# A change to a kernel

A Trainium2 kernel in Tile for eight cores. Each change is traced through the code before it is run; then its result is given, and at the end why.

## The inputs

From the reference program:

~~~python
kernel_name = 'mk_seq_preln_d1_jaxref_r8_28afbf'
~~~

The reference program's inputs, by name, type and shape, before any split over the cores:

~~~text
L0_attn_x: bfloat16 [8, 1024, 128]
L0_attn_w_wave: bfloat16 [128, 24]
L0_attn_b_wave: bfloat16 [24]
L0_attn_w_query: bfloat16 [128, 128]
L0_attn_b_query: bfloat16 [128]
L0_attn_key_weight: bfloat16 [16]
L0_attn_w_se1: bfloat16 [128, 32]
L0_attn_b_se1: bfloat16 [32]
L0_attn_w_se2: bfloat16 [32, 128]
L0_attn_b_se2: bfloat16 [128]
L0_attn_w_out: bfloat16 [128, 128]
L0_ffn_shared_w1: bfloat16 [512, 128]
L0_ffn_shared_w2: bfloat16 [128, 512]
L0_ffn_experts_w1: bfloat16 [8, 512, 128]
L0_ffn_experts_w2: bfloat16 [8, 128, 512]
L0_ffn_gate_w: bfloat16 [8, 128]
~~~

## The kernel

This version passes the check below. Lines that stand in the diff are not repeated here, as marked.

~~~python
import numpy as np
import ml_dtypes
import concourse.bass as bass
import concourse.tile as tile
from concourse import mybir
F32 = mybir.dt.float32
BF16 = mybir.dt.bfloat16
U16 = mybir.dt.uint16
I16 = mybir.dt.int16
OP = mybir.AluOpType
ACT = mybir.ActivationFunctionType
AX = mybir.AxisListType
NT = 8
NA = 17
NE = 8
DELTA = 2.0 ** -12
def input_shard_spec():
    return {"L0_attn_x": (("core_a", "core_b", "hbm"), None, None)}
def _consts():
    bf = ml_dtypes.bfloat16
    ident = np.eye(128, dtype=np.float32)
    center = ident - 1.0 / 128
    m = np.arange(128, dtype=np.float32)
    lk = np.zeros((128, 7, 2, 128), np.float32)
    for di in range(7):
        d = di - 3
        for ab in range(2):
            lk[0:6:2, di, ab, :] = m + ab
            lk[1:6:2, di, ab, :] = -1.0
            lk[6:9, di, ab, :] = 128.0 * d
            lk[9, di, ab, :] = -DELTA
            lk[10, di, ab, :] = 0.5 if ab == 0 else -0.5
    cb = np.concatenate([ident, center, lk.reshape(128, -1)], axis=1).astype(bf)
    p = np.arange(128, dtype=np.float32)[:, None]
    t = np.arange(8, dtype=np.float32)[None, :]
    rep = lambda v: np.broadcast_to(np.asarray(v, np.float32)[None, :], (128, len(v)))
    cf = np.concatenate([
        p + 128 * t,
        p,
        rep(np.arange(-16, 17)),
        rep(np.arange(17)),
        rep(np.arange(8)),
        rep([-0.5]),
        rep(np.arange(17) - 100.0),
        (np.arange(128)[:, None] % 16 == np.arange(16)[None, :]),
        (np.arange(128)[:, None] // 16 == np.arange(8)[None, :]),
        rep([1e-5]),
    ], axis=1).astype(np.float32)
    return cb, cf
def kernel(tc, ins, outs):
    nc = tc.nc
    out = outs[0]
    x_d = ins["L0_attn_x"]
    cb_np, cf_np = _consts()
    cb_d = nc.inline_tensor(cb_np, name="cbf")
    cf_d = nc.inline_tensor(cf_np, name="cff")
    from contextlib import ExitStack
    with ExitStack() as st:
        const = st.enter_context(tc.sbuf_pool(name="const", bufs=1))
        work = st.enter_context(tc.sbuf_pool(name="work", bufs=1))
        rot = st.enter_context(tc.sbuf_pool(name="rot", bufs=2))
        ps_v = st.enter_context(tc.psum_pool(name="ps_v", bufs=2))
        ps_o = st.enter_context(tc.psum_pool(name="ps_o", bufs=1))
        ps_h = st.enter_context(tc.psum_pool(name="ps_h", bufs=4))
# ... lines 65 to 87 stand in the diff
        l_idx = cf[:, 0:8]
        l_loc = cf[:, 8:9]
        sgrid = cf[:, 9:42]
        agrid = cf[:, 42:59]
        eidx = cf[:, 59:67]
        nhalf = cf[:, 67:68]
# ... lines 94 to 112 stand in the diff
        w2v = ins["L0_ffn_experts_w2"].rearrange("e d h -> d e h")
        nc.sync.dma_start(out=w1n[:, 32:36, :], in_=ins["L0_ffn_shared_w1"].rearrange("(c p) d -> p c d", p=128))
        nc.sync.dma_start(out=w2n[:, 8, :], in_=ins["L0_ffn_shared_w2"][:, :])
        nc.sync.dma_start(out=w1n[:, 0:16, :], in_=w1v[:, 0:16, :])
# ... lines 117 to 134 stand in the diff
            L = 128 * (2 * w + 1)
            zpad = (L - 160 - 32 * a) // 2
            bufs = []
            for i in range(1):
                h = const.tile([128, 2, L], BF16, name=f"H{a}_{i}")
                if zpad > 0:
                    nc.gpsimd.memset(h[:, :, 0:zpad], 0.0)
# ... lines 142 to 282 stand in the diff
        t = work.tile(ST, F32, name="t")
        e = work.tile(ST, BF16, name="e")
        ne = work.tile(ST, BF16, name="ne")
        wt = const.tile(ST, BF16, name="wt")
        zsum = work.tile(SG, F32, name="zsum")
        zw = work.tile(SG, F32, name="zw")
        def table_exp(hh):
            eng = nc.vector if hh == 0 else nc.gpsimd
            q4 = slice(4 * hh, 4 * hh + 4)
            eng.tensor_tensor(out=t[:, q4], in0=ac[:, q4].unsqueeze(2).to_broadcast(S4), in1=g[:, q4].unsqueeze(3).to_broadcast(S4), op=OP.mult)
            eng.tensor_tensor(out=t[:, q4], in0=t[:, q4], in1=mx[:, q4].unsqueeze(3).to_broadcast(S4), op=OP.subtract)
            nc.scalar.activation(e[:, q4], t[:, q4], ACT.Exp)
        def table_norm(hh):
            eng = nc.vector if hh == 0 else nc.gpsimd
            q4 = slice(4 * hh, 4 * hh + 4)
            nc.vector.tensor_tensor(out=ne[:, q4], in0=e[:, q4], in1=cnt[:, q4].unsqueeze(2).to_broadcast(S4), op=OP.mult)
            nc.vector.tensor_reduce(out=zsum[:, q4], in_=ne[:, q4], axis=AX.X, op=OP.add)
            nc.vector.tensor_tensor(out=ne[:, q4], in0=ne[:, q4], in1=env[:, q4].unsqueeze(2).to_broadcast(S4), op=OP.mult)
            nc.vector.tensor_reduce(out=zw[:, q4], in_=ne[:, q4], axis=AX.X, op=OP.add)
            eng.tensor_tensor(out=e[:, q4], in0=e[:, q4], in1=env[:, q4].unsqueeze(2).to_broadcast(S4), op=OP.mult)
            nc.vector.scalar_tensor_tensor(out=zw[:, q4], in0=zsum[:, q4], scalar=1e-8, in1=zw[:, q4], op0=OP.mult, op1=OP.add)
            nc.vector.reciprocal(zw[:, q4], zw[:, q4])
            nc.vector.tensor_tensor(out=wt[:, q4], in0=e[:, q4], in1=zw[:, q4].unsqueeze(3).to_broadcast(S4), op=OP.mult)
        w1T = const.tile([128, 36, 128], BF16, name="w1T")
        w2T = const.tile([128, 36, 128], BF16, name="w2T")
        gwT = const.tile([128, 8], BF16, name="gwT")
        def moe_weights():
            pg = ps_h.tile([128, 8], BF16, name="pg", tag="h")
            nc.tensor.transpose(pg[:], gw[:], ident[0:8, 0:8])
            nc.scalar.copy(gwT[:], pg[:])
            for b0 in (32, 0, 8, 16, 24):
                nb = 4 if b0 == 32 else 8
                for src, dst in ((w1n, w1T), (w2n, w2T)):
                    pw = ps_h.tile([128, 8, 128], BF16, name="pw", tag="h")
                    for k in range(nb):
                        b = b0 + k
                        blk = src[:, b, :] if src is w1n else src[:, b // 4, 128 * (b % 4):128 * (b % 4) + 128]
# ... lines 320 to 362 stand in the diff
            for a0 in range(0, NA, 4):
                na = min(4, NA - a0)
                for a in range(a0, a0 + na):
                    hits(P, a)
                for j in range(2):
                    T = 2 * P + j
                    pv = ps_v.tile([128, 4, 128], F32, name="pv")
                    for a in range(a0, a0 + na):
                        bufs, w, zpad = HB[a]
                        H = bufs[0]
                        da = [d for d in range(-w, w + 1) if 0 <= T + d < NT]
                        for d in da:
                            nc.tensor.matmul(pv[:, a - a0, :], H[:, j, (w - d) * 128:(w - d) * 128 + 128], xn[:, T + d, :],
                                             start=(d == da[0]), stop=(d == da[-1]))
                    pd = rot.tile([128, 4, 128], BF16, name="pd", bufs=10)
                    nc.vector.tensor_tensor(out=pd[:, 0:na, :].rearrange("p a (h d) -> p a h d", h=8),
                                            in0=pv[:, 0:na, :].rearrange("p a (h d) -> p a h d", h=8),
                                            in1=wt[:, T, :, a0:a0 + na].rearrange("p h a -> p a h").unsqueeze(3).to_broadcast([128, na, 8, 16]), op=OP.mult)
                    pds.append((j, a0, na, pd))
            for j in range(2):
                for (jj, a0, na, pd) in pds:
                    if jj == j:
                        for a in range(a0, a0 + na):
                            nc.tensor.matmul(po[:, j, :], pd[:, a - a0, :], ident, start=(a == 0), stop=(a == NA - 1))
            nc.scalar.copy(og[P // 2][:, 2 * (P % 2):2 * (P % 2) + 2, :], po[:])
        ST2 = {}
        def post(G):
            ogf = og[G][:].rearrange("p t l -> p (t l)")
            pz1 = ps_h.tile([32, 512], F32, name="pz1", tag="h")
            nc.tensor.matmul(pz1[:], wse1[:], ogf, start=True, stop=True)
            s1 = rot.tile([32, 512], BF16, name="s1")
            nc.scalar.activation(s1[:], pz1[:], ACT.Silu, bias=bsef[0:32, 0:1])
            pz2 = ps_h.tile([128, 512], F32, name="pz2", tag="h")
            nc.tensor.matmul(pz2[:], wse2[:], s1[:], start=True, stop=True)
            s2 = rot.tile([128, 512], BF16, name="s2")
            nc.scalar.activation(s2[:], pz2[:], ACT.Tanh, bias=bsef[:, 1:2], scale=0.5)
            gt = rot.tile([128, 512], BF16, name="gt")
            nc.vector.scalar_tensor_tensor(out=gt[:], in0=s2[:], scalar=1.0, in1=ogf, op0=OP.add, op1=OP.mult)
            pw_o = ps_h.tile([128, 4, 128], F32, name="pw_o", tag="h")
            for i in range(4):
                nc.tensor.matmul(pw_o[:, i, :], gt[:, i::4], wout[:], start=True, stop=True)
            so = rot.tile([128, 4, 128], F32, name="so", bufs=2)
            nc.scalar.activation(so[:], pw_o[:], ACT.Silu, scale=0.5)
            x2 = work.tile([128, 4, 128], F32, name=f"x2{G}")
            nc.vector.tensor_tensor(out=x2[:], in0=so[:], in1=xr[:, G], op=OP.add)
            st2 = work.tile([128, 4, 6], F32, name=f"st2{G}")
            mv2 = work.tile([128, 4, 2], F32, name=f"mv2{G}")
            rstd2 = work.tile([128, 4], F32, name=f"rstd2{G}")
            for i in range(4):
                nc.vector.bn_stats(out=st2[:, i, :], in_=x2[:, i, :])
            for i in range(4):
                nc.vector.bn_aggr(out=mv2[:, i, :], in_=st2[:, i, :])
            nc.gpsimd.tensor_scalar(out=rstd2[:], in0=mv2[:, :, 1], scalar1=1e-5, scalar2=None, op0=OP.add)
            nc.gpsimd.tensor_tensor(out=rstd2[:], in0=rstd2[:], in1=nhalf.to_broadcast([128, 4]), op=OP.pow)
            xn2 = rot.tile([128, 4, 128], BF16, name="xn2")
            for i in range(4):
                nc.vector.tensor_scalar(out=xn2[:, i, :], in0=x2[:, i, :], scalar1=mv2[:, i, 0:1], scalar2=rstd2[:, i:i + 1],
                                        op0=OP.subtract, op1=OP.mult)
            px2 = ps_h.tile([128, 4, 128], BF16, name="px2", tag="h")
            for i in range(4):
                nc.tensor.transpose(px2[:, i, :], xn2[:, i, :], ident)
            xT2 = rot.tile([128, 512], BF16, name="xT2")
            nc.scalar.copy(xT2[:], px2[:].rearrange("p t l -> p (t l)"))
            pl = ps_h.tile([128, 4, 8], F32, name="pl", tag="h")
            for i in range(4):
                nc.tensor.matmul(pl[:, i, :], xT2[:, 128 * i:128 * i + 128], gwT[:], start=True, stop=True)
            lg = work.tile([128, 4, 8], F32, name=f"lg{G}")
            nc.vector.tensor_copy(lg[:], pl[:])
            top = work.tile([128, 4, 8], F32, name=f"top{G}")
            tix = work.tile([128, 4, 8], U16, name=f"tix{G}")
            for i in range(4):
                nc.vector.max(out=top[:, i, :], in_=lg[:, i, :])
                nc.vector.max_index(out=tix[:, i, :], in_max=top[:, i, :], in_values=lg[:, i, :])
            tif = work.tile([128, 4, 2], F32, name=f"tif{G}")
            nc.vector.tensor_copy(tif[:], tix[:, :, 0:2])
            gd = work.tile([128, 4], F32, name=f"gd{G}")
            nc.vector.tensor_tensor(out=gd[:], in0=top[:, :, 0], in1=top[:, :, 1], op=OP.subtract)
            g2 = work.tile([128, 4, 2], F32, name=f"g2{G}")
            nc.scalar.activation(gd[:], gd[:], ACT.Tanh, scale=0.5)
            nc.vector.tensor_scalar(out=g2[:, :, 0], in0=gd[:], scalar1=0.5, scalar2=0.5, op0=OP.mult, op1=OP.add)
            nc.vector.tensor_scalar(out=g2[:, :, 1], in0=gd[:], scalar1=-0.5, scalar2=0.5, op0=OP.mult, op1=OP.add)
            gates = work.tile([128, 4, 8], F32, name=f"gates{G}")
            gtmp = work.tile([128, 4, 8], F32, name=f"gtmp{G}")
            S8 = [128, 4, 8]
            for k, dst in ((0, gates), (1, gtmp)):
                nc.vector.tensor_tensor(out=dst[:], in0=eidx.unsqueeze(1).to_broadcast(S8), in1=tif[:, :, k:k + 1].to_broadcast(S8), op=OP.is_equal)
                nc.vector.tensor_tensor(out=dst[:], in0=dst[:], in1=g2[:, :, k:k + 1].to_broadcast(S8), op=OP.mult)
            nc.vector.tensor_tensor(out=gates[:], in0=gates[:], in1=gtmp[:], op=OP.add)
            acc = work.tile([128, 4, 128], F32, name=f"acc{G}")
            ob = const.tile([128, 4, 128], BF16, name=f"ob{G}")
            ST2[G] = (x2, xT2, gates, acc, ob)
        def experts(G, exs):
            x2, xT2, gates, acc, ob = ST2[G]
            for ex in exs:
                hs = rot.tile([128, 4, 512], BF16, name="hs", bufs=3)
                for c in range(4):
                    ph = ps_h.tile([128, 512], F32, name="ph", tag="h")
                    nc.tensor.matmul(ph[:], w1T[:, 4 * ex + c, :], xT2[:], start=True, stop=True)
                    nc.scalar.activation(hs[:, c, :], ph[:], ACT.Silu)
                py = ps_y.tile([128, 4, 128], F32, name="py", tag="py")
                for i in range(4):
                    for c in range(4):
                        nc.tensor.matmul(py[:, i, :], hs[:, c, 128 * i:128 * i + 128], w2T[:, 4 * ex + c, :], start=(c == 0), stop=(c == 3))
                if ex == 8:
                    nc.vector.tensor_tensor(out=acc[:], in0=py[:], in1=x2[:], op=OP.add)
                else:
                    dst = ob if ex == 7 else acc
                    for i in range(4):
                        nc.vector.scalar_tensor_tensor(out=dst[:, i, :], in0=py[:, i, :], scalar=gates[:, i, ex:ex + 1], in1=acc[:, i, :],
                                                       op0=OP.mult, op1=OP.add)
        every = [w1n[:, 0:32, :].rearrange("p (r k) d -> p r (k d)", r=8), w2n[:, 0:8, :]]
        def send(G):
            ob = ST2[G][4]
            with tc.collective(replica_groups=[list(range(8))], shared_outs=[every[G]], sems=1) as cc:
                (recv,) = cc.sems
                cc.remote_dma_broadcast_einops(every[G], ob[:].rearrange("p t d -> p (t d)"), remote_sem=recv, repeat="R p f -> S p R f")
                cc.wait_inc(recv, 16, acquire=[every[G]])
# ... lines 480 to 498 stand in the diff
        post(1)
        experts(0, [2, 3, 4, 5, 6, 7])
        send(0)
        experts(1, [8, 0, 1, 2, 3, 4, 5, 6, 7])
        send(1)
~~~

## The check

Each version is built for the chip and then run in the instruction-level simulator with its race detector on. The run must end, and the outputs must be finite and agree with the reference within bounds. A version can fail by a data race, a semaphore race, a deadlock, NaN or inf, wrong values, a read of memory that it has not written, or a refusal by the build. The simulator fills memory that was never written with NaN and refuses most reads of bytes that still belong to an earlier tile. Tile gives a tile its slot at its first write; tiles of one tag take their slots in the order in which the code first writes them, while other ready work may be reordered; a deadlock over slots is found when the kernel is built.

## Change 1, to the kernel above

~~~diff
--- before.py
+++ after.py
@@ -65,23 +65,23 @@
         ps_y = st.enter_context(tc.psum_pool(name="ps_y", bufs=1))
         xs = const.tile([128, NT, 128], BF16, name="xs")
         x_v = x_d[0].rearrange("(t p) d -> p t d", p=128)
+        cb1 = const.tile([128, 256], BF16, name="cb1")
         nc.sync.dma_start(out=xs[:, 0:4, :], in_=x_v[:, 0:4, :])
+        nc.scalar.dma_start(out=cb1[:], in_=cb_d[:, 0:256])
         nc.sync.dma_start(out=xs[:, 4:8, :], in_=x_v[:, 4:8, :])
+        wcat = const.tile([128, 152], BF16, name="wcat")
+        nc.scalar.dma_start(out=wcat[:, 24:152], in_=ins["L0_attn_w_query"][:, :])
+        nc.gpsimd.dma_start(out=wcat[:, 0:24], in_=ins["L0_attn_w_wave"][:, :])
+        bcat = const.tile([128, 40], BF16, name="bcat")
+        nc.gpsimd.dma_start(out=bcat[:, 0:24], in_=ins["L0_attn_b_wave"][:].partition_broadcast(128))
         NCF = cf_np.shape[1]
-        cb1 = const.tile([128, 256], BF16, name="cb1")
-        nc.scalar.dma_start(out=cb1[:], in_=cb_d[:, 0:256])
-        wcat = const.tile([128, 152], BF16, name="wcat")
-        nc.scalar.dma_start(out=wcat[:, 0:24], in_=ins["L0_attn_w_wave"][:, :])
-        nc.scalar.dma_start(out=wcat[:, 24:152], in_=ins["L0_attn_w_query"][:, :])
-        bcat = const.tile([128, 40], BF16, name="bcat")
-        bq = const.tile([128, 1], BF16, name="bq")
-        nc.gpsimd.dma_start(out=bcat[:, 0:24], in_=ins["L0_attn_b_wave"][:].partition_broadcast(128))
         cf = const.tile([128, NCF], F32, name="cf")
         nc.sync.dma_start(out=cf[:], in_=cf_d[:, :])
-        nc.gpsimd.dma_start(out=bq[:], in_=ins["L0_attn_b_query"][:].unsqueeze(1))
-        nc.gpsimd.dma_start(out=bcat[:, 24:40], in_=ins["L0_attn_key_weight"][:].partition_broadcast(128))
         cb2 = const.tile([12, 7 * 2 * 128], BF16, name="cb2")
         nc.sync.dma_start(out=cb2[:], in_=cb_d[0:12, 256:256 + 7 * 2 * 128])
+        bq = const.tile([128, 1], BF16, name="bq")
+        nc.sync.dma_start(out=bq[:], in_=ins["L0_attn_b_query"][:].unsqueeze(1))
+        nc.sync.dma_start(out=bcat[:, 24:40], in_=ins["L0_attn_key_weight"][:].partition_broadcast(128))
         ident = cb1[:, 0:128]
         center = cb1[:, 128:256]
         lk = cb2[:].rearrange("k (d a m) -> k d a m", d=7, a=2)
@@ -94,19 +94,6 @@
         agm = cf[:, 68:85]
         kmask = cf[:, 85:101]
         hmask = cf[:, 101:109]
-        eps = cf[:, 109:110]
-        wse1 = const.tile([128, 32], BF16, name="wse1")
-        nc.sync.dma_start(out=wse1[:], in_=ins["L0_attn_w_se1"][:, :])
-        wse2 = const.tile([32, 128], BF16, name="wse2")
-        nc.scalar.dma_start(out=wse2[:], in_=ins["L0_attn_w_se2"][:, :])
-        bse1 = const.tile([32, 1], BF16, name="bse1")
-        bse2 = const.tile([128, 1], BF16, name="bse2")
-        nc.sync.dma_start(out=bse1[:], in_=ins["L0_attn_b_se1"][:].unsqueeze(1))
-        nc.scalar.dma_start(out=bse2[:], in_=ins["L0_attn_b_se2"][:].unsqueeze(1))
-        wout = const.tile([128, 128], BF16, name="wout")
-        nc.sync.dma_start(out=wout[:], in_=ins["L0_attn_w_out"][:, :])
-        gw = const.tile([8, 128], BF16, name="gw")
-        nc.scalar.dma_start(out=gw[:], in_=ins["L0_ffn_gate_w"][:, :])
         w1n = const.tile([128, 36, 128], BF16, name="w1n")
         w2n = const.tile([128, 9, 512], BF16, name="w2n")
         w1v = ins["L0_ffn_experts_w1"].rearrange("e (c p) d -> p (e c) d", p=128)
@@ -117,18 +104,25 @@
         nc.sync.dma_start(out=w2n[:, 0:4, :], in_=w2v[:, 0:4, :])
         nc.sync.dma_start(out=w1n[:, 16:32, :], in_=w1v[:, 16:32, :])
         nc.sync.dma_start(out=w2n[:, 4:8, :], in_=w2v[:, 4:8, :])
+        wse1 = const.tile([128, 32], BF16, name="wse1")
+        nc.sync.dma_start(out=wse1[:], in_=ins["L0_attn_w_se1"][:, :])
+        wse2 = const.tile([32, 128], BF16, name="wse2")
+        nc.sync.dma_start(out=wse2[:], in_=ins["L0_attn_w_se2"][:, :])
+        bse1 = const.tile([32, 1], BF16, name="bse1")
+        bse2 = const.tile([128, 1], BF16, name="bse2")
+        nc.sync.dma_start(out=bse1[:], in_=ins["L0_attn_b_se1"][:].unsqueeze(1))
+        nc.sync.dma_start(out=bse2[:], in_=ins["L0_attn_b_se2"][:].unsqueeze(1))
+        wout = const.tile([128, 128], BF16, name="wout")
+        nc.sync.dma_start(out=wout[:], in_=ins["L0_attn_w_out"][:, :])
+        gw = const.tile([8, 128], BF16, name="gw")
+        nc.sync.dma_start(out=gw[:], in_=ins["L0_ffn_gate_w"][:, :])
         xr = const.tile([128, 2, 4, 128], BF16, name="xr")
         nc.sync.dma_start(out=xr[:], in_=x_d[0].rearrange("(g p i) d -> p g i d", g=2, i=4))
         bcf = const.tile([128, 24], F32, name="bcf")
-        nc.gpsimd.tensor_copy(bcf[:], bcat[:, 0:24])
         bqf = const.tile([128, 1], F32, name="bqf")
-        nc.gpsimd.tensor_copy(bqf[:], bq[:])
         keys = const.tile([128, 8], F32, name="keys")
         kcol = const.tile([128, 17], F32, name="kcol")
-        nc.gpsimd.tensor_tensor(out=kcol[:, 0:16], in0=bcat[:, 24:40], in1=kmask, op=OP.mult)
         bsef = const.tile([128, 2], F32, name="bsef")
-        nc.gpsimd.tensor_copy(bsef[0:32, 0:1], bse1[:])
-        nc.gpsimd.tensor_scalar(out=bsef[:, 1:2], in0=bse2[:], scalar1=0.5, scalar2=None, op0=OP.mult)
         HB = []
         for a in range(NA):
             w = 1 if a < 8 else (2 if a < 16 else 3)
@@ -142,141 +136,199 @@
                     nc.gpsimd.memset(h[:, :, L - zpad:L], 0.0)
                 bufs.append(h)
             HB.append((bufs, w, zpad))
-        warm = const.tile([128, 1], F32, name="warm")
-        nc.vector.memset(warm[:], 0.0)
-        nc.scalar.activation(warm[:], warm[:], ACT.Sqrt)
+        PC = {}
+        def codes(P, js=(0, 1)):
+            dmax = 3 if P < 3 else 1
+            dmin = -3 if P > 0 else -1
+            if P not in PC:
+                c0 = 112 if dmax == 3 else (3 - dmax) * 128
+                c1 = 784 if dmin == -3 else (3 - dmin) * 128 + 128
+                PC[P] = (rot.tile([128, 2, 2, 896], I16, name="AB", bufs=2), rot.tile([128, 2, 896], BF16, name="C", bufs=2),
+                         rot.tile([128, 2, 160], BF16, name="C0", bufs=2), c0, c1)
+            AB = PC[P][0]
+            for j in js:
+                for ab in range(2):
+                    parts = [[d for d in (3, 2, 1, 0) if d <= dmax], [d for d in (-1, -2, -3) if d >= dmin]]
+                    for dl in parts:
+                        pu = ps_h.tile([128, 512], F32, name="pu", tag="h")
+                        o = 0
+                        first = None
+                        for d in dl:
+                            l0, l1 = (112, 128) if d == 3 else ((0, 16) if d == -3 else (0, 128))
+                            if first is None:
+                                first = (3 - d) * 128 + l0
+                            nc.tensor.matmul(pu[:, o:o + l1 - l0], lk[0:11, d + 3, ab, :], rows[0:11, 2 * P + j, l0:l1], start=True, stop=True)
+                            o += l1 - l0
+                        nc.scalar.copy(AB[:, j, ab, first:first + o], pu[:, 0:o])
+        def products(P):
+            AB, C, C0, c0, c1 = PC[P]
+            nc.vector.tensor_tensor(out=C[:, :, c0:c1], in0=AB[:, :, 0, c0:c1], in1=AB[:, :, 1, c0:c1], op=OP.mult)
+            nc.vector.tensor_tensor(out=C0[:], in0=AB[:, :, 0, 368:528], in1=AB[:, :, 1, 368:528], op=OP.add)
+        def hits(P, a):
+            _, C, C0, c0, c1 = PC[P]
+            bufs, w, zpad = HB[a]
+            H = bufs[0]
+            b0 = (3 - w) * 128
+            lo = max(b0 + zpad, c0)
+            hi = min(b0 + zpad + 160 + 32 * a, c1)
+            if a == 0:
+                nc.vector.tensor_scalar(out=H[:, :, 368 - b0:528 - b0], in0=C0[:], scalar1=0.0, scalar2=None, op0=OP.is_equal)
+            else:
+                nc.vector.tensor_scalar(out=H[:, :, lo - b0:hi - b0], in0=C[:, :, lo:hi], scalar1=float(a * a), scalar2=None, op0=OP.is_equal)
         px = ps_h.tile([128, NT, 128], BF16, name="px", tag="h")
         xT = const.tile([128, NT, 128], BF16, name="xT")
-        for hh in range(2):
+        warm = const.tile([128, 2], F32, name="warm")
+        whi = const.tile([128, 152], BF16, name="whi")
+        wlo = const.tile([128, 152], BF16, name="wlo")
+        stats = work.tile([128, NT, 6], F32, name="stats")
+        mv = work.tile([128, NT, 2], F32, name="mv")
+        rstd = work.tile([128, NT], F32, name="rstd")
+        xn = const.tile([128, NT, 128], BF16, name="xn")
+        rhl = work.tile([128, 2, NT], BF16, name="rhl")
+        rb = work.tile([128, NT * 128], F32, name="rb")
+        zT = work.tile([128, NT * 128], F32, name="zT")
+        SW = [128, NT, 24]
+        zw_ = work.tile(SW, F32, name="zw_")
+        th = work.tile([128, NT, 3, 8], F32, name="th")
+        s3 = work.tile([128, NT, 3], F32, name="s3")
+        fr = work.tile([128, NT], F32, name="fr")
+        lp = work.tile([128, NT], F32, name="lp")
+        lpg = work.tile([128, NT], F32, name="lpg")
+        dec = work.tile([128, NT], F32, name="dec")
+        rd = work.tile([128, NT], F32, name="rd")
+        rq = work.tile([128, NT, 2], F32, name="rq")
+        sp = work.tile([128, NT, 12], BF16, name="sp")
+        r1 = work.tile([128, NT, 2], F32, name="r1")
+        r2 = work.tile([128, NT, 2], F32, name="r2")
+        rows = work.tile([12, NT, 128], BF16, name="rows")
+        def transpose_x(hh):
             for i in range(4 * hh, 4 * hh + 4):
                 nc.tensor.transpose(px[:, i, :], xs[:, i, :], ident)
             nc.scalar.copy(xT[:, 4 * hh:4 * hh + 4, :], px[:, 4 * hh:4 * hh + 4, :])
-        pc = ps_h.tile([128, 152], F32, name="pc", tag="h")
-        nc.tensor.matmul(pc[:], center, wcat[:], start=True, stop=True)
-        whi = const.tile([128, 152], BF16, name="whi")
-        nc.scalar.copy(whi[:], pc[:])
-        wlo = const.tile([128, 152], BF16, name="wlo")
-        nc.vector.tensor_tensor(out=wlo[:], in0=pc[:], in1=whi[:], op=OP.subtract)
-        stats = work.tile([128, NT, 6], F32, name="stats")
-        mv = work.tile([128, NT, 2], F32, name="mv")
-        rstd = work.tile([128, NT], F32, name="rstd")
-        for i in range(NT):
-            nc.vector.bn_stats(out=stats[:, i, :], in_=xs[:, i, :])
-        for i in range(NT):
-            nc.vector.bn_aggr(out=mv[:, i, :], in_=stats[:, i, :])
-        nc.scalar.activation(rstd[:], mv[:, :, 1], ACT.Sqrt, bias=eps)
-        nc.vector.reciprocal(rstd[:], rstd[:])
-        pzw = ps_y.tile([128, NT, 24], F32, name="pzw", tag="py")
-        for i in range(NT):
-            nc.tensor.matmul(pzw[:, i, :], xT[:, i, :], whi[:, 0:24], start=True, stop=False)
-            nc.tensor.matmul(pzw[:, i, :], xT[:, i, :], wlo[:, 0:24], start=False, stop=True)
-        SW = [128, NT, 24]
-        zw_ = work.tile(SW, F32, name="zw_")
-        nc.vector.tensor_tensor(out=zw_[:], in0=pzw[:], in1=rstd[:].unsqueeze(2).to_broadcast(SW), op=OP.mult)
-        nc.vector.tensor_tensor(out=zw_[:], in0=zw_[:], in1=bcf[:].unsqueeze(1).to_broadcast(SW), op=OP.add)
-        nc.scalar.activation(zw_[:], zw_[:], ACT.Silu)
-        th = work.tile([128, NT, 3, 8], F32, name="th")
-        zw4 = zw_[:].rearrange("p t (k h) -> p t k h", k=3)
-        nc.scalar.activation(th[:, :, 0:3:2, :], zw4[:, :, 0:3:2, :], ACT.Tanh, scale=0.5)
-        nc.scalar.activation(th[:, :, 1, :], zw4[:, :, 1, :], ACT.Tanh)
-        s3 = work.tile([128, NT, 3], F32, name="s3")
-        nc.vector.tensor_reduce(out=s3[:], in_=th[:], axis=AX.X, op=OP.add)
-        fr = work.tile([128, NT], F32, name="fr")
-        nc.vector.tensor_scalar(out=fr[:], in0=s3[:, :, 0], scalar1=7.5 / 8, scalar2=8.5, op0=OP.mult, op1=OP.add)
-        lp = work.tile([128, NT], F32, name="lp")
-        nc.vector.tensor_scalar(out=lp[:], in0=s3[:, :, 1], scalar1=2.0, scalar2=l_loc, op0=OP.mult, op1=OP.add)
-        rq = work.tile([128, NT, 2], F32, name="rq")
-        nc.vector.reciprocal(rq[:, :, 0], fr[:])
-        nc.vector.tensor_tensor(out=rq[:, :, 1], in0=lp[:], in1=rq[:, :, 0], op=OP.mult)
-        sp = work.tile([128, NT, 12], BF16, name="sp")
-        nc.gpsimd.memset(sp[:, :, 10:12], 1.0)
-        r1 = work.tile([128, NT, 2], F32, name="r1")
-        r2 = work.tile([128, NT, 2], F32, name="r2")
-        nc.vector.tensor_copy(sp[:, :, 0:2], rq[:])
-        nc.vector.tensor_tensor(out=r1[:], in0=rq[:], in1=sp[:, :, 0:2], op=OP.subtract)
-        nc.gpsimd.tensor_copy(sp[:, :, 6:10:3], sp[:, :, 0:1].to_broadcast([128, NT, 2]))
-        nc.vector.tensor_copy(sp[:, :, 2:4], r1[:])
-        nc.vector.tensor_tensor(out=r2[:], in0=r1[:], in1=sp[:, :, 2:4], op=OP.subtract)
-        nc.vector.tensor_copy(sp[:, :, 4:6], r2[:])
-        nc.vector.tensor_copy(sp[:, :, 8], r2[:, :, 0])
-        nc.vector.tensor_copy(sp[:, :, 7], r1[:, :, 0])
-        rows = work.tile([12, NT, 128], BF16, name="rows")
-        pr = ps_h.tile([12, NT, 128], BF16, name="pr", tag="h")
-        for hh in range(2):
-            for i in range(4 * hh, 4 * hh + 4):
+        def normalize(tiles):
+            for i in tiles:
+                nc.vector.tensor_scalar(out=xn[:, i, :], in0=xs[:, i, :], scalar1=mv[:, i, 0:1], scalar2=rstd[:, i:i + 1],
+                                        op0=OP.subtract, op1=OP.mult)
+        order = {mybir.EngineType.PE, mybir.EngineType.Activation, mybir.EngineType.DVE}
+        with tc.manual_schedule(engines=order):
+            nc.vector.memset(warm[:, 0:1], 0.0)
+            nc.vector.memset(warm[:, 1:2], 1e-5)
+            eps = warm[:, 1:2]
+            nc.gpsimd.tensor_copy(bcf[:], bcat[:, 0:24])
+            nc.gpsimd.memset(sp[:, :, 10:12], 1.0)
+            nc.scalar.activation(warm[:, 0:1], warm[:, 0:1], ACT.Sqrt)
+            transpose_x(0)
+            pc = ps_h.tile([128, 152], F32, name="pc", tag="h")
+            nc.tensor.matmul(pc[:], center, wcat[:], start=True, stop=True)
+            nc.scalar.copy(whi[:], pc[:])
+            transpose_x(1)
+            for i in range(NT):
+                nc.vector.bn_stats(out=stats[:, i, :], in_=xs[:, i, :])
+            for i in range(NT):
+                nc.vector.bn_aggr(out=mv[:, i, :], in_=stats[:, i, :])
+            nc.vector.tensor_tensor(out=wlo[:], in0=pc[:], in1=whi[:], op=OP.subtract)
+            nc.scalar.activation(rstd[:], mv[:, :, 1], ACT.Sqrt, bias=eps)
+            nc.vector.reciprocal(rstd[:], rstd[:])
+            nc.vector.tensor_copy(rhl[:, 0], rstd[:])
+            pzw = ps_y.tile([128, NT, 24], F32, name="pzw", tag="py")
+            for i in range(NT):
+                nc.tensor.matmul(pzw[:, i, :], xT[:, i, :], whi[:, 0:24], start=True, stop=False)
+                nc.tensor.matmul(pzw[:, i, :], xT[:, i, :], wlo[:, 0:24], start=False, stop=True)
+            nc.vector.tensor_tensor(out=zw_[:], in0=pzw[:], in1=rstd[:].unsqueeze(2).to_broadcast(SW), op=OP.mult)
+            nc.vector.tensor_tensor(out=rhl[:, 1], in0=rstd[:], in1=rhl[:, 0], op=OP.subtract)
+            nc.vector.tensor_tensor(out=zw_[:], in0=zw_[:], in1=bcf[:].unsqueeze(1).to_broadcast(SW), op=OP.add)
+            nc.scalar.activation(zw_[:], zw_[:], ACT.Silu)
+            zw4 = zw_[:].rearrange("p t (k h) -> p t k h", k=3)
+            nc.scalar.activation(th[:, :, 0:3:2, :], zw4[:, :, 0:3:2, :], ACT.Tanh, scale=0.5)
+            nc.scalar.activation(th[:, :, 1, :], zw4[:, :, 1, :], ACT.Tanh)
+            normalize(range(0, 4))
+            pzs = []
+            for hh in range(2):
+                prb = ps_h.tile([128, 512], F32, name="prb", tag="h")
+                for i in range(4):
+                    for k in range(2):
+                        nc.tensor.matmul(prb[:, 128 * i:128 * i + 128], rhl[:, k, 4 * hh + i:4 * hh + i + 1].to_broadcast([128, 128]), ident,
+                                         start=(k == 0), stop=(k == 1))
+                nc.scalar.copy(rb[:, 512 * hh:512 * hh + 512], prb[:])
+                pz = ps_v.tile([128, 512], F32, name="pz", tag="pv")
+                xh = xT[:, 4 * hh:4 * hh + 4, :].rearrange("p t l -> p (t l)")
+                nc.tensor.matmul(pz[:], whi[:, 24:152], xh, start=True, stop=False)
+                nc.tensor.matmul(pz[:], wlo[:, 24:152], xh, start=False, stop=True)
+                pzs.append(pz)
+            nc.vector.tensor_reduce(out=s3[:], in_=th[:], axis=AX.X, op=OP.add)
+            nc.vector.tensor_scalar(out=fr[:], in0=s3[:, :, 0], scalar1=7.5 / 8, scalar2=8.5, op0=OP.mult, op1=OP.add)
+            nc.vector.tensor_scalar(out=lp[:], in0=s3[:, :, 1], scalar1=2.0, scalar2=l_loc, op0=OP.mult, op1=OP.add)
+            nc.vector.reciprocal(rq[:, :, 0], fr[:])
+            nc.vector.scalar_tensor_tensor(out=lpg[:], in0=s3[:, :, 1], scalar=2.0, in1=l_idx, op0=OP.mult, op1=OP.add)
+            nc.vector.tensor_tensor(out=rq[:, :, 1], in0=lp[:], in1=rq[:, :, 0], op=OP.mult)
+            nc.vector.tensor_scalar(out=dec[:], in0=s3[:, :, 2], scalar1=4.75 / 8, scalar2=5.25, op0=OP.mult, op1=OP.add)
+            nc.vector.tensor_copy(sp[:, :, 0:2], rq[:])
+            nc.vector.tensor_scalar(out=dec[:], in0=dec[:], scalar1=0.1, scalar2=None, op0=OP.max)
+            nc.vector.tensor_tensor(out=r1[:], in0=rq[:], in1=sp[:, :, 0:2], op=OP.subtract)
+            nc.vector.reciprocal(rd[:], dec[:])
+            nc.vector.tensor_copy(sp[:, :, 2:4], r1[:])
+            nc.vector.tensor_copy(sp[:, :, 6:10:3], sp[:, :, 0:1].to_broadcast([128, NT, 2]))
+            nc.vector.tensor_tensor(out=r2[:], in0=r1[:], in1=sp[:, :, 2:4], op=OP.subtract)
+            nc.vector.tensor_copy(sp[:, :, 7], r1[:, :, 0])
+            nc.vector.tensor_copy(sp[:, :, 4:6], r2[:])
+            nc.vector.tensor_copy(sp[:, :, 8], r2[:, :, 0])
+            nc.vector.scalar_tensor_tensor(out=rd[:], in0=rd[:], scalar=-1.0, in1=fr[:], op0=OP.mult, op1=OP.mult)
+            pr = ps_h.tile([12, NT, 128], BF16, name="pr", tag="h")
+            for i in range(NT):
                 nc.tensor.transpose(pr[:, i, :], sp[:, i, :], ident)
-            nc.scalar.copy(rows[:, 4 * hh:4 * hh + 4, :], pr[:, 4 * hh:4 * hh + 4, :])
-        xn = const.tile([128, NT, 128], BF16, name="xn")
-        for i in range(NT):
-            nc.gpsimd.tensor_scalar(out=xn[:, i, :], in0=xs[:, i, :], scalar1=mv[:, i, 0:1], scalar2=rstd[:, i:i + 1],
-                                    op0=OP.subtract, op1=OP.mult)
-        rhl = work.tile([128, 2, NT], BF16, name="rhl")
-        nc.vector.tensor_copy(rhl[:, 0], rstd[:])
-        nc.vector.tensor_tensor(out=rhl[:, 1], in0=rstd[:], in1=rhl[:, 0], op=OP.subtract)
-        rb = work.tile([128, NT * 128], F32, name="rb")
-        zT = work.tile([128, NT * 128], F32, name="zT")
-        pq = ps_y.tile([128, NT, 8], F32, name="pq", tag="py")
-        nc.vector.tensor_reduce(out=kcol[:, 16:17], in_=kcol[:, 0:16], axis=AX.X, op=OP.add)
-        nc.vector.tensor_scalar(out=keys[:], in0=hmask, scalar1=kcol[:, 16:17], scalar2=None, op0=OP.mult)
-        for hh in range(2):
-            cs = slice(512 * hh, 512 * hh + 512)
-            prb = ps_h.tile([128, 512], F32, name="prb", tag="h")
-            for i in range(4):
-                for k in range(2):
-                    nc.tensor.matmul(prb[:, 128 * i:128 * i + 128], rhl[:, k, 4 * hh + i:4 * hh + i + 1].to_broadcast([128, 128]), ident,
-                                     start=(k == 0), stop=(k == 1))
-            nc.scalar.copy(rb[:, cs], prb[:])
-            pz = ps_h.tile([128, 512], F32, name="pz", tag="h")
-            xh = xT[:, 4 * hh:4 * hh + 4, :].rearrange("p t l -> p (t l)")
-            nc.tensor.matmul(pz[:], whi[:, 24:152], xh, start=True, stop=False)
-            nc.tensor.matmul(pz[:], wlo[:, 24:152], xh, start=False, stop=True)
-            nc.vector.tensor_tensor(out=zT[:, cs], in0=pz[:], in1=rb[:, cs], op=OP.mult)
-            nc.scalar.activation(zT[:, cs], zT[:, cs], ACT.Silu, bias=bqf[:])
-            for i in range(4 * hh, 4 * hh + 4):
+            SH = [128, NT, 33]
+            pos = work.tile(SH, F32, name="pos")
+            nc.gpsimd.tensor_tensor(out=pos[:], in0=sgrid.unsqueeze(1).to_broadcast(SH), in1=fr[:].unsqueeze(2).to_broadcast(SH), op=OP.mult)
+            nc.gpsimd.tensor_tensor(out=pos[:], in0=pos[:], in1=lpg[:].unsqueeze(2).to_broadcast(SH), op=OP.add)
+            SA = [128, NT, NA]
+            enx = work.tile(SA, F32, name="enx")
+            nc.gpsimd.tensor_tensor(out=enx[:], in0=agrid.unsqueeze(1).to_broadcast(SA), in1=rd[:].unsqueeze(2).to_broadcast(SA), op=OP.mult)
+            nc.gpsimd.tensor_copy(bqf[:], bq[:])
+            nc.gpsimd.tensor_tensor(out=kcol[:, 0:16], in0=bcat[:, 24:40], in1=kmask, op=OP.mult)
+            for hh in range(2):
+                cs = slice(512 * hh, 512 * hh + 512)
+                nc.vector.tensor_tensor(out=zT[:, cs], in0=pzs[hh][:], in1=rb[:, cs], op=OP.mult)
+            nc.scalar.copy(rows[:, 0:2, :], pr[:, 0:2, :])
+            for hh in range(2):
+                cs = slice(512 * hh, 512 * hh + 512)
+                nc.scalar.activation(zT[:, cs], zT[:, cs], ACT.Silu, bias=bqf[:])
+            codes(0, (0,))
+            nc.vector.tensor_reduce(out=kcol[:, 16:17], in_=kcol[:, 0:16], axis=AX.X, op=OP.add)
+            nc.vector.tensor_scalar(out=keys[:], in0=hmask, scalar1=kcol[:, 16:17], scalar2=None, op0=OP.mult)
+            v1 = work.tile(SH, F32, name="v1")
+            nc.vector.tensor_scalar(out=v1[:], in0=pos[:], scalar1=-DELTA, scalar2=None, op0=OP.is_ge)
+            vld = work.tile(SH, F32, name="vld")
+            nc.vector.scalar_tensor_tensor(out=vld[:], in0=pos[:], scalar=1024.0 - DELTA, in1=v1[:], op0=OP.is_lt, op1=OP.mult)
+            cnt = work.tile(SA, BF16, name="cnt")
+            nc.vector.tensor_copy(cnt[:, :, 0:1], vld[:, :, 16:17])
+            nc.vector.tensor_tensor(out=cnt[:, :, 1:17], in0=vld[:, :, 17:33], in1=vld[:, :, 0:16][:, :, ::-1], op=OP.add)
+            ok = work.tile(SA, F32, name="ok")
+            nc.vector.tensor_scalar(out=ok[:], in0=cnt[:], scalar1=0.0, scalar2=None, op0=OP.is_gt)
+            am = work.tile(SA, F32, name="am")
+            am2 = work.tile(SA, F32, name="am2")
+            amx = work.tile([128, NT, 2], F32, name="amx")
+            nc.vector.tensor_tensor(out=am[:], in0=ok[:], in1=agrid.unsqueeze(1).to_broadcast(SA), op=OP.mult)
+            nc.vector.tensor_tensor(out=am2[:], in0=ok[:], in1=agm.unsqueeze(1).to_broadcast(SA), op=OP.mult)
+            nc.vector.tensor_reduce(out=amx[:, :, 1], in_=am[:], axis=AX.X, op=OP.max)
+            nc.vector.tensor_reduce(out=amx[:, :, 0], in_=am2[:], axis=AX.X, op=OP.min)
+            normalize(range(4, 5))
+            nc.vector.tensor_scalar(out=amx[:, :, 0], in0=amx[:, :, 0], scalar1=100.0, scalar2=None, op0=OP.add)
+            ac = work.tile(SA, F32, name="ac")
+            nc.vector.tensor_tensor(out=ac[:], in0=agrid.unsqueeze(1).to_broadcast(SA), in1=amx[:, :, 0:1].to_broadcast(SA), op=OP.max)
+            nc.vector.tensor_tensor(out=ac[:], in0=ac[:], in1=amx[:, :, 1:2].to_broadcast(SA), op=OP.min)
+            SG = [128, NT, 8]
+            pq = ps_y.tile([128, NT, 8], F32, name="pq", tag="py")
+            g = work.tile(SG, F32, name="g")
+            for i in range(NT):
                 nc.tensor.matmul(pq[:, i, :], zT[:, 128 * i:128 * i + 128], keys[:], start=True, stop=True)
-        lpg = work.tile([128, NT], F32, name="lpg")
-        nc.vector.scalar_tensor_tensor(out=lpg[:], in0=s3[:, :, 1], scalar=2.0, in1=l_idx, op0=OP.mult, op1=OP.add)
-        dec = work.tile([128, NT], F32, name="dec")
-        nc.vector.tensor_scalar(out=dec[:], in0=s3[:, :, 2], scalar1=4.75 / 8, scalar2=5.25, op0=OP.mult, op1=OP.add)
-        SH = [128, NT, 33]
-        pos = work.tile(SH, F32, name="pos")
-        nc.gpsimd.tensor_tensor(out=pos[:], in0=sgrid.unsqueeze(1).to_broadcast(SH), in1=fr[:].unsqueeze(2).to_broadcast(SH), op=OP.mult)
-        nc.gpsimd.tensor_tensor(out=pos[:], in0=pos[:], in1=lpg[:].unsqueeze(2).to_broadcast(SH), op=OP.add)
-        v1 = work.tile(SH, F32, name="v1")
-        nc.vector.tensor_scalar(out=v1[:], in0=pos[:], scalar1=-DELTA, scalar2=None, op0=OP.is_ge)
-        vld = work.tile(SH, F32, name="vld")
-        nc.vector.scalar_tensor_tensor(out=vld[:], in0=pos[:], scalar=1024.0 - DELTA, in1=v1[:], op0=OP.is_lt, op1=OP.mult)
-        SA = [128, NT, NA]
-        cnt = work.tile(SA, BF16, name="cnt")
-        nc.vector.tensor_copy(cnt[:, :, 0:1], vld[:, :, 16:17])
-        nc.vector.tensor_tensor(out=cnt[:, :, 1:17], in0=vld[:, :, 17:33], in1=vld[:, :, 0:16][:, :, ::-1], op=OP.add)
-        ok = work.tile(SA, F32, name="ok")
-        nc.vector.tensor_scalar(out=ok[:], in0=cnt[:], scalar1=0.0, scalar2=None, op0=OP.is_gt)
-        am = work.tile(SA, F32, name="am")
-        am2 = work.tile(SA, F32, name="am2")
-        nc.gpsimd.tensor_tensor(out=am[:], in0=ok[:], in1=agrid.unsqueeze(1).to_broadcast(SA), op=OP.mult)
-        amx = work.tile([128, NT, 2], F32, name="amx")
-        nc.gpsimd.tensor_tensor(out=am2[:], in0=ok[:], in1=agm.unsqueeze(1).to_broadcast(SA), op=OP.mult)
-        nc.vector.tensor_reduce(out=amx[:, :, 1], in_=am[:], axis=AX.X, op=OP.max)
-        nc.vector.tensor_reduce(out=amx[:, :, 0], in_=am2[:], axis=AX.X, op=OP.min)
-        nc.vector.tensor_scalar(out=amx[:, :, 0], in0=amx[:, :, 0], scalar1=100.0, scalar2=None, op0=OP.add)
-        ac = work.tile(SA, F32, name="ac")
-        nc.vector.tensor_tensor(out=ac[:], in0=agrid.unsqueeze(1).to_broadcast(SA), in1=amx[:, :, 0:1].to_broadcast(SA), op=OP.max)
-        nc.vector.tensor_tensor(out=ac[:], in0=ac[:], in1=amx[:, :, 1:2].to_broadcast(SA), op=OP.min)
-        rd = work.tile([128, NT], F32, name="rd")
-        nc.vector.tensor_scalar(out=dec[:], in0=dec[:], scalar1=0.1, scalar2=None, op0=OP.max)
-        nc.vector.reciprocal(rd[:], dec[:])
-        nc.vector.scalar_tensor_tensor(out=rd[:], in0=rd[:], scalar=-1.0, in1=fr[:], op0=OP.mult, op1=OP.mult)
-        enx = work.tile(SA, F32, name="enx")
-        nc.gpsimd.tensor_tensor(out=enx[:], in0=agrid.unsqueeze(1).to_broadcast(SA), in1=rd[:].unsqueeze(2).to_broadcast(SA), op=OP.mult)
-        SG = [128, NT, 8]
-        g = work.tile(SG, F32, name="g")
-        nc.vector.scalar_tensor_tensor(out=g[:], in0=pq[:], scalar=0.25, in1=fr[:].unsqueeze(2).to_broadcast(SG), op0=OP.mult, op1=OP.mult)
-        mx = work.tile(SG, F32, name="mx")
-        mx2 = work.tile(SG, F32, name="mx2")
-        nc.vector.tensor_tensor(out=mx[:], in0=g[:], in1=amx[:, :, 0:1].to_broadcast(SG), op=OP.mult)
-        nc.vector.tensor_tensor(out=mx2[:], in0=g[:], in1=amx[:, :, 1:2].to_broadcast(SG), op=OP.mult)
-        nc.vector.tensor_tensor(out=mx[:], in0=mx[:], in1=mx2[:], op=OP.max)
+            codes(0, (1,))
+            nc.vector.scalar_tensor_tensor(out=g[:], in0=pq[:], scalar=0.25, in1=fr[:].unsqueeze(2).to_broadcast(SG), op0=OP.mult, op1=OP.mult)
+            mx = work.tile(SG, F32, name="mx")
+            mx2 = work.tile(SG, F32, name="mx2")
+            nc.vector.tensor_tensor(out=mx[:], in0=g[:], in1=amx[:, :, 0:1].to_broadcast(SG), op=OP.mult)
+            nc.vector.tensor_tensor(out=mx2[:], in0=g[:], in1=amx[:, :, 1:2].to_broadcast(SG), op=OP.mult)
+            nc.vector.tensor_tensor(out=mx[:], in0=mx[:], in1=mx2[:], op=OP.max)
+            nc.scalar.copy(rows[:, 2:8, :], pr[:, 2:8, :])
         ST = [128, NT, 8, NA]
         S4 = [128, 4, 8, NA]
         env = work.tile(SA, BF16, name="env")
@@ -320,43 +372,6 @@
                         nc.tensor.transpose(pw[:, k, :], blk, ident)
                     nc.scalar.copy(dst[:, b0:b0 + nb, :], pw[:, 0:nb, :])
         og = [const.tile([128, 4, 128], BF16, name=f"og{G}") for G in range(2)]
-        PC = {}
-        def codes(P):
-            dmax = 3 if P < 3 else 1
-            dmin = -3 if P > 0 else -1
-            AB = rot.tile([128, 2, 2, 896], I16, name="AB", bufs=2)
-            c0 = 112 if dmax == 3 else (3 - dmax) * 128
-            c1 = 784 if dmin == -3 else (3 - dmin) * 128 + 128
-            for j in range(2):
-                for ab in range(2):
-                    parts = [[d for d in (3, 2, 1, 0) if d <= dmax], [d for d in (-1, -2, -3) if d >= dmin]]
-                    for dl in parts:
-                        pu = ps_h.tile([128, 512], F32, name="pu", tag="h")
-                        o = 0
-                        first = None
-                        for d in dl:
-                            l0, l1 = (112, 128) if d == 3 else ((0, 16) if d == -3 else (0, 128))
-                            if first is None:
-                                first = (3 - d) * 128 + l0
-                            nc.tensor.matmul(pu[:, o:o + l1 - l0], lk[0:11, d + 3, ab, :], rows[0:11, 2 * P + j, l0:l1], start=True, stop=True)
-                            o += l1 - l0
-                        nc.scalar.copy(AB[:, j, ab, first:first + o], pu[:, 0:o])
-            C = rot.tile([128, 2, 896], BF16, name="C", bufs=2)
-            nc.vector.tensor_tensor(out=C[:, :, c0:c1], in0=AB[:, :, 0, c0:c1], in1=AB[:, :, 1, c0:c1], op=OP.mult)
-            C0 = rot.tile([128, 2, 160], BF16, name="C0", bufs=2)
-            nc.vector.tensor_tensor(out=C0[:], in0=AB[:, :, 0, 368:528], in1=AB[:, :, 1, 368:528], op=OP.add)
-            PC[P] = (C, C0, c0, c1)
-        def hits(P, a):
-            C, C0, c0, c1 = PC[P]
-            bufs, w, zpad = HB[a]
-            H = bufs[0]
-            b0 = (3 - w) * 128
-            lo = max(b0 + zpad, c0)
-            hi = min(b0 + zpad + 160 + 32 * a, c1)
-            if a == 0:
-                nc.vector.tensor_scalar(out=H[:, :, 368 - b0:528 - b0], in0=C0[:], scalar1=0.0, scalar2=None, op0=OP.is_equal)
-            else:
-                nc.vector.tensor_scalar(out=H[:, :, lo - b0:hi - b0], in0=C[:, :, lo:hi], scalar1=float(a * a), scalar2=None, op0=OP.is_equal)
         def pair(P):
             po = ps_o.tile([128, 2, 128], F32, name="po")
             pds = []
@@ -480,19 +495,26 @@
             ov = out[:, 512 * G:512 * G + 512, :].rearrange("r (p i) d -> p r (i d)", i=4)
             nc.sync.dma_start(out=ov[:, 0:4], in_=every[G][:, 0:4])
             nc.scalar.dma_start(out=ov[:, 4:8], in_=every[G][:, 4:8])
-        codes(0)
-        table_exp(0)
-        nc.scalar.activation(env[:], enx[:], ACT.Exp)
-        table_exp(1)
+        with tc.manual_schedule(engines=order):
+            table_exp(0)
+            nc.scalar.activation(env[:], enx[:], ACT.Exp)
+            table_exp(1)
+            products(0)
+            normalize(range(5, 8))
         table_norm(0)
         codes(1)
+        products(1)
         pair(0)
         table_norm(1)
+        nc.gpsimd.tensor_copy(bsef[0:32, 0:1], bse1[:])
+        nc.gpsimd.tensor_scalar(out=bsef[:, 1:2], in0=bse2[:], scalar1=0.5, scalar2=None, op0=OP.mult)
         moe_weights()
         codes(2)
+        products(2)
         pair(1)
         post(0)
         codes(3)
+        products(3)
         pair(2)
         experts(0, [8, 0, 1])
         pair(3)
~~~

### Trace

1. Hunks in order.
   - Hunk 1 reorders the loads of `cb1`, `wcat`, `bcat`, `bq`, `cf` and `cb2` and changes the queues of `wcat[:, 0:24]`, `bq` and `bcat[:, 24:40]`.
   - Hunk 2 drops `eps = cf[:, 109:110]` and the small loads that hunk 3 brings back on `nc.sync`. Hunk 3 also removes the gpsimd preparation of `bcf`, `bqf`, `kcol` and `bsef`.
   - Hunk 4 makes `codes` take `js`, splits off `products`, hoists `hits`, and puts the front end inside `tc.manual_schedule(engines=order)`. It moves `pz` from tag "h" to `ps_v` tag "pv", copies `rows` in the pieces 0:2 and 2:8, moves `xn`, `am`, `am2` and one `sp` copy to VectorE, and turns `warm` into [128, 2].
   - Hunk 5 removes the old `codes` and `hits`.
   - Hunk 6 changes the final call order.

2. Moved loads: does any reader come before its writer?
   - `wcat[:, 24:152]` and `wcat[:, 0:24]` together cover 152 columns, and both are written before the `pc` matmul.
   - `bcat[:, 0:24]` precedes the `bcf` copy. `bcat[:, 24:40]` precedes `kcol`. `bq` precedes `bqf`.
   - None of these DMAs casts (BF16 tiles throughout) or transposes, so the Trainium skill's DMA page, which ties only casts and accumulation to GpSimd, leaves them free to go on SP.
   - `gw`, `wse1`, `wse2` and `wout` are loaded before `moe_weights` and `post`.

3. Moved preparation.
   - `bcf` is copied before the `zw_` add, and `bqf` before the `zT` Silu.
   - `kcol[:, 0:16]` is written before its reduce, which fills column 16 for `keys`.
   - `bsef` is written just before `moe_weights()`, ahead of `post(0)`, its first reader.
   - `eps` is now `warm[:, 1:2]`, memset to 1e-5 ahead of the Sqrt that uses it. The warm-up activation touches only column 0. All bytes that are read have a writer.

4. Do the `sp` columns keep their contents?
   - Columns 0:2 hold `rq`, 2:4 `r1`, 4:6 `r2`; 6 and 9 hold column 0 (slice 6:10:3); 7 and 8 hold the residuals; 10:12 hold 1.0 from the gpsimd memset.
   - Each write is traced before the transposes into `pr`. The interleaved `dec`/`rd` chain is add, max with 0.1, reciprocal, times -`fr`, the same arithmetic. `rd` is finished before `enx` reads it.

5. The partial copy `rows[:, 0:2, :]` comes before `codes(0, (0,))`. Does some shift d need another row?
   - The operand is `rows[0:11, 2 * P + j, l0:l1]`. For P=0, j is 0 or 1, so only rows 0 and 1 are read, whatever d is.
   - `codes(1)`, with rows 2 and 3, follows the copy of 2:8, as do P=2 and P=3 (rows 4 to 7). The last trip reads row 7, which has been copied.

6. Coverage of AB for P=0: dmax 3, dmin -1, c0 = 112, c1 = 640.
   - First part: `first`=112, length 16+3*128=400, reaching 512. Second: `first`=512, length 128, reaching 640.
   - `products(0)` runs after both j calls and reads 112:640 and 368:528. No hole.
   - P=3 has dmax 1 and dmin -3: c0=256, c1=784. d=1,0 fill 256:512 and d=-1,-2,-3 fill 512:784. Complete.

7. AB, C and C0 are now created together with two slots each.
   - AB of P=2 needs AB of P=0 free; its readers are in `products(0)`, already traced.
   - C of P=2 is first written in `products(2)`, after `pair(0)`, whose hits are the last readers of C of P=0. C of P=3 comes after `pair(1)`. No circular wait.

8. Tag "h", 4 slots, is the sharp point, because `pr` stays live until `rows[:, 2:8, :]`, which on the ordered ScalarE follows all eight `pu` copies of P=0.
   - First writes: `px`, `pc`, `prb`, `prb`, taking four slots. `pr` needs one back: `px` is free after the second `xT` copy, which needs nothing later.
   - `codes(0, (0,))` makes 2 ab × 2 parts = 4 `pu` tiles. Free for them are the slots of `pc` (last reader `wlo`) and both `prb` (last readers the `rb` copies). The first three take these.
   - The fourth: must it take the slot held by `pr`? That would be a cycle, since the `pr` copy stands behind the fourth `pu`'s own copy on ScalarE. Under Tile the scheduler allocates from a pool of free slots, not by a fixed turn, so the fourth takes the slot of the first `pu` once ScalarE has copied it. Trips 5 to 8 go round the same three slots. `pr` then leaves at the final copy.
   - So three slots carry the eight tiles. This closes on free-pool allocation; a strict rotation would have hung at the fourth `pu`.

9. `pz` with tag "pv": [128, 512] F32 is 2 KiB, one bank, the same size as `pv`. Two `pz` fill both slots and both are read by the `zT` multiplies before any `pv` is written. The bank sum stays 2+1+4+1 = 8.

10. Cross-engine cycle with fixed order on PE, ScalarE and VectorE?
    - PE: transposes 0, `pc`, transposes 1, `pzw`, `prb`/`pz` twice, `pr`, `pu` (j=0), `pq`, `pu` (j=1).
    - ScalarE: warm, `xT` low, `whi`, `xT` high, Sqrt, Silu, two Tanh, two `rb` copies, `rows` 0:2, two `zT` Silus, `pu` copies, then `rows` 2:8.
    - VectorE: statistics, `wlo`, reciprocal, `rhl`, `zw_`, normalize 0 to 3, the `sp` chain, `zT`, masks, `g`.
    - `pzw` needs `wlo`, which needs `whi` from ScalarE; neither needs `pzw`. `pr` needs `sp`, which needs `th`; ScalarE's Tanh stands ahead of the `rb` copies. `zT` needs `rb` and `pz`, both issued earlier. `pq` needs `keys` and the Silu, neither of which needs `pq` or the later `pu`. `pq` reuses the single "py" slot after the first `zw_` multiply.
    - Every edge points forward in program order.

11. `pr` is copied in two ScalarE reads after PE finished it; PE then writes only other banks, so the PSUM page's bank collision does not arise. `rows` 2:8 is disjoint from the rows PE reads for P=0.

12. Operands: `zT` takes one PSUM input (`pzs[hh]`) and one SBUF input. `wlo` and `g` likewise take one from PSUM. `normalize` uses fp32 [P,1] scalars of one dtype. GpSimd touches only SBUF. `normalize` covers 0-3, 4 and 5-7, all eight tiles; `pair(0)` needs 0 to 4.

13. Final order: `table_exp(0)`, `env`, `table_exp(1)`, `products(0)`, `normalize(5..7)`, then `table_norm(0)`, which reads `env` after its write. Each `products(P)` follows `codes(P)` and precedes `pair(P)`. `hits` unpacks five fields, matching the tuple. The body of `manual_schedule` is not printed.

14. Weighing: no missing writer, uncovered column or backward edge turned up. The riskiest new access is the late read of `pr` across eight `pu` tiles on four slots; free-slot allocation, with three slots cycling, closes it. The residual risk is a slot deadlock there. The forecast is a pass.

Verdict before the run: it passes the check (chance of passing: 84 in 100).

### Result

The version passed the check.

## Why change 1 passed

A near version read memory that it had not written, or went out of bounds:

~~~text
concourse.bass_interp.WorkerFailure: Worker process crashed during simulation: 1 (exit code 1), 2 (exit code 1), 3 (exit code 1), 4 (exit code 1), 5 (exit code 1), 6 (exit code 1), 7 (exit code 1), 8 (exit code 1)
Worker 1 raised RuntimeError: Attempt to read data for sbuf tensor xn_214 (id: 51) accessed memory that's uninitialized
(The other workers' errors are in this exception's `raised`, and on stderr.)
~~~

From that version to this one:

~~~diff
--- before.py
+++ after.py
@@ -501,4 +501,5 @@
             table_exp(1)
             products(0)
+            normalize(range(5, 8))
         table_norm(0)
         codes(1)
~~~

One place that could break, as the near version shows, is the split of the normalisation. The kernel before the change filled `xn` in one loop, `for i in range(NT):`, on GpSimd. The change spreads the eight tiles over three calls: `normalize(range(0, 4))`, `normalize(range(4, 5))` and, after `products(0)`, `normalize(range(5, 8))`.

The readers are the matmuls on `xn[:, T + d, :]` in `pair`. For `pair(0)`, T is 0 or 1 and d reaches 3, so tiles 0 to 4 are enough. `pair(1)` has T of 2 and 3. With `w` = 2, from a = 8, T = 3 and d = 2 give tile 5, and a = 16 reaches tile 6. `pair(2)` reaches tile 7.

The near version differs only by lacking `normalize(range(5, 8))`, and its message says that data of `xn_214` was uninitialized when read. The message names neither the slice of `xn` nor the reader; by program order the first is likely tile 5 in `pair(1)`.

The deciding rule comes from the check and the message: each slice that a matmul reads needs a writer before that read, and a tile partly written stays unwritten elsewhere. In the passing version the third call stands before `pair(0)`, so every slice has one. The long-held `pr` also holds, because slots are handed out from a free pool.

On a chip. No chip run of this version is shown, and a pass in the simulator leaves that open.

The trace in hindsight. Step 12 decided it for the near version's risk: it lists the three `normalize` calls as "all eight tiles" and gives `pair(0)` tiles 0 to 4, which recounts correctly. It does not work out the later pairs, whose reads reach tiles 5 to 7, and step 14 ranks the late read of `pr` above this. Step 8 rests on allocation from free slots, and its count stands: eight `pu` tiles over three free slots while `pr` holds the fourth. Steps 10 and 13 take the body of `manual_schedule` on trust, which is not printed. The result settles for the build and the simulator the slot doubt at `pr` and the ordered engine streams.

To carry over. When one loop that fills a buffer is split into several calls placed apart, add up the ranges of the calls and set them against the highest index each later reader reaches, here `T + d` for each pair.
